# A change to a kernel

A Trainium2 kernel in raw Bass. Each change is traced through the code before it is run; then its result is given, and at the end why.

## The inputs

From the reference program:

~~~python
kernel_name = 'mk_gnn_ffn_d2_gnn_r32_0a91ad'
~~~

The reference program's inputs, by name, type and shape:

~~~text
x: float32 [3125, 256]
src: int32 [50000]
dst: int32 [50000]
edge_type_16: int32 [50000]
L0_gnn_W_self: float32 [3, 256, 256]
L0_gnn_W_neigh: float32 [3, 256, 256]
L0_gnn_bias: float32 [3, 256]
L0_ffn_gamma: float32 [256]
L0_ffn_beta: float32 [256]
L0_ffn_Wr: float32 [256, 8]
L0_ffn_br: float32 [8]
L0_ffn_W1: float32 [8, 256, 512]
L0_ffn_b1: float32 [8, 512]
L0_ffn_W2: float32 [8, 512, 256]
L0_ffn_b2: float32 [8, 256]
L1_gnn_relvectors: float32 [16, 256]
L1_gnn_w_ih: float32 [768, 256]
L1_gnn_w_hh: float32 [768, 256]
L1_gnn_b_ih: float32 [768]
L1_gnn_b_hh: float32 [768]
L1_ffn_gate_w: float32 [256, 16]
L1_ffn_gate_b: float32 [16]
L1_ffn_w1: float32 [16, 256, 512]
L1_ffn_b1: float32 [16, 512]
L1_ffn_w2: float32 [16, 512, 256]
L1_ffn_b2: float32 [16, 256]
L1_ffn_gamma: float32 [256]
L1_ffn_beta: float32 [256]
~~~

## The kernel

This version passes the check below. Parts that the changes do not touch are left out, as marked.

~~~python
from contextlib import ExitStack
import numpy as np
import concourse.bass as bass
from concourse import mybir
F32 = mybir.dt.float32
F16 = mybir.dt.float16
I32 = mybir.dt.int32
ALU = mybir.AluOpType
ACT = mybir.ActivationFunctionType
AX = mybir.AxisListType
P = 128
N_NODES = 3125
D = 256
KD = D // P
N_EDGES = 50000
N_REL = 16
NT = -(-N_NODES // P)
NP = NT * P
LAST = N_NODES - (NT - 1) * P
REL_ROW = -(-LAST // 32) * 32
EROWS = 80
ECOLS = N_EDGES // EROWS
BLOCK = 125
KB = ECOLS // BLOCK
# ... lines 25 to 29 left out
BANKS = 3
# ... lines 31 to 42 left out
LO_SCALE = 2048.0
# ... lines 44 to 62 left out
        def sem(name):
            self.held.append(self.nc.alloc_semaphore(tag + name))
            return self.held[-1]
        return sem
def at_start(k):
    return isinstance(k, int) and k == 0
def tile_loop(engine, step, n=2, ahead=0, behind=0):
    first = max(1, -(-behind // n))
# ... lines 71 to 80 left out
def early(t):
    return isinstance(t, int) and t < 0
def rows(t):
    return bass.ds(t * P, P)
def used_rows(t, whole=False):
    return slice(0, REL_ROW) if isinstance(t, int) and t == NT - 1 and not whole else slice(0, P)
def tile_of(a, t):
    return a[:, bass.ds(t, 1), :].rearrange("p a d -> p (a d)")
# ... lines 89 to 94 left out
def build_counts(nc, ins, cst, dr):
    with ExitStack() as ctx:
        sb = lambda n, s, d=F32: ctx.enter_context(nc.sbuf_tensor(n, s, d))
        sem = cst.semaphores.stage("graph_")
        pb = lambda n: ctx.enter_context(nc.psum_tensor(n, [P, BANK], F32))
# ... lines 100 to 102 left out
        at = 6 * ECOLS
# ... lines 104 to 115 left out
        first = sb("first", [EROWS, KB])
        block_no, block_i = sb("block_no", [P, WG]), sb("block_i", [P, WG], I32)
        inside, begin, begin_i = sb("inside", [P, WG]), sb("begin", [P, WG]), sb("begin_i", [P, WG], I32)
        key_row, key_place, key_rel, key_node = (sb(f"key_{n}", [P, NWIN], F16) for n in ("row", "place", "rel", "node"))
# ... lines 120 to 125 left out
        zeros = sb("zeros", [P, D])
# ... lines 127 to 132 left out
        ps = [pb(f"ps_counts{i}") for i in range(2 * BANKS)]
# ... lines 134 to 137 left out
        consts, slow_consts, zeroed, filled = sem("consts"), sem("slow_consts"), sem("zeroed"), sem("filled")
# ... lines 139 to 162 left out
        with nc.Block() as block:
            @block.sync
            def _(sp):
# ... lines 166 to 173 left out
                for g in range(WG):
                    sp.wait_ge(edges_loaded[g], 16)
# ... lines 176 to 183 stand in the diff
                    out, pattern, base=base, channel_multiplier=step, allow_small_or_imprecise_dtypes=True)
                nc.gpsimd.memset(tail[:], TAG + (NOWHERE << 16)).then_inc(padded, 1)
# ... lines 186 to 197 left out
                for g in range(WG):
                    pool.indirect_dma_start(rows_at[:, g, :], None, blocks, bass.IndirectOffsetOnAxis(
                        ap=block_i[:, g:g + 1], axis=0)).then_inc(rows_loaded[g], 16)
                for g in range(WG):
                    if g < 2:
                        pool.wait_ge(begin_ready, g + 1)
                    pool.indirect_dma_start(edges[:, g, :], None, dr.packed, bass.IndirectOffsetOnAxis(
                        ap=begin_i[:, g:g + 1], axis=0)).then_inc(edges_loaded[g], 16)
# ... lines 206 to 224 left out
            def _(dve):
# ... lines 226 to 288 left out
                def step(it, b):
                    dve.wait_ge(bank_done, it * BANKS + BANKS)
                    def one_hot(out, numbers, keys, n):
                        mine = keys[:, bass.ds(it * WSTEP, WSTEP)].rearrange("p (a j) -> p a j", a=BANKS)
                        return nc.vector.tensor_tensor(out, numbers[:, 0:n, :].unsqueeze(1).to_broadcast([P, BANKS, n, SUB]),
                                                       mine.unsqueeze(2).to_broadcast([P, BANKS, n, SUB]), ALU.is_equal)
                    one_hot(is_row[b][:], row_no, key_row, P)
                    one_hot(is_place[b][:], place_no, key_place, PLACES)
                    one_hot(is_rel[b][:, :, 0:N_REL, :], row_no, key_rel, N_REL)
                    one_hot(is_node[b][:], row_no, key_node, WIN).then_inc(hot, 1)
# ... lines 299 to 327 left out
                edge, node, tile_no, rel, row, u, low_u, key, node_key, tile_off = (x.bitcast(F32) for x in words_of[0:10])
# ... lines 329 to 470 left out
            def _(act):
                act.dma_start(raw[:, 2], ins["edge_type_16"].rearrange("(p e) -> p e", p=EROWS)).then_inc(edge_loaded, 16)
                nc.scalar.preload_act_table(ACT.Copy)
                act.sem_inc(moved, BANKS * 2)
                def step(it, b):
                    for a in range(BANKS):
                        act.wait_ge(bank_done, (it + 2) * BANKS + a + 1)
                        nc.scalar.copy(cst.counts[:, :, bass.ds((it * BANKS + a) * SUB * WIN, SUB * WIN)].rearrange("p s (j n) -> p s j n", j=SUB),
                                       ps[b * BANKS + a][:, 0:SUB * PLACES].rearrange("p (j s n) -> p s j n", j=SUB, n=WIN)).then_inc(moved, 1)
                steps(act, step, 0, STEPS - 1)
                step(STEPS - 1, 0)
# ... lines 482 to 506 left out
        sb = lambda n, s, d=F32: ctx.enter_context(nc.sbuf_tensor(tag + n, s, d))
        sem = cst.semaphores.stage(tag)
        weights, bias, w_loaded = cst.layer_weights, cst.layer_bias, cst.layer_loaded
        w_count = 16 * LAYER_LOADS * (layer + 1)
        B = 4
        h = cst.layer_rows[0:B]
        hn = [sb(f"hn{b}", [P, D])[:] for b in range(2)] if norm else h
# ... lines 514 to 516 left out
        small = [sb(f"small{b}", [P, 10]) for b in range(2)]
# ... lines 518 to 521 left out
        stored = [sem(f"stored{b}") for b in range(2)]
# ... lines 523 to 525 left out
        loop = lambda engine, step, ahead=3: tile_loop(engine, step, n=B, ahead=ahead, behind=2)
# ... lines 527 to 531 left out
                def step(k, b):
                    t = k * B + b
                    if not past(t + B):
                        sp.wait_ge(normed if norm else turned, t + 1)
                        load(t + B, b)
                    sp.wait_ge(own_ready, t + 1)
                    sp.dma_start(dr.own[rows(t), :], own[b % 2][:]).then_inc(stored[b % 2], 16)
# ... lines 539 to 626 left out
            def _(pool):
                def step(k, b):
                    t = k * 2 + b
                    pool.wait_ge(rest_ready, t + 1)
                    live = used_rows(t, norm)
                    nc.gpsimd.tensor_tensor(parts[live, bass.ds(t, 1), D:2 * D].rearrange("p a d -> p (a d)"),
                                            rest[b][live, :], cst.lo_scale[live, :], ALU.mult).then_inc(lo_ready, 1)
                tile_loop(pool, step)
def aggregate(nc, ins, cst, dr, tag, parts, target, relu=False, residual=None, mixture=None,
              next_layer=None):
    with ExitStack() as ctx:
        sb = lambda n, s, d=F32: ctx.enter_context(nc.sbuf_tensor(tag + n, s, d))
        pair = lambda n, s, d=F32: [sb(f"{n}{b}", s, d) for b in range(2)]
        bank = lambda n, s: [ctx.enter_context(nc.psum_tensor(tag + f"{n}{b}", s, F32)) for b in range(2)]
        sem = cst.semaphores.stage(tag)
        own, total, out = cst.layer_rows[0:2], pair("total", [P, D]), pair("out", [P, D])
        ps = bank("ps", [P, 2 * D])
        loaded = [sem(f"loaded{b}") for b in range(2)]
        stored = [sem(f"stored{b}") for b in range(2)]
        summed, taken, ready = sem("summed"), sem("taken"), sem("ready")
        if mixture is not None:
# ... lines 648 to 651 left out
            weights, bias, scale, shift = sb("router", [P, KD, E]), sb("bias", [P, E]), *cst.layer_rows[4:6]
# ... lines 653 to 659 left out
        loop = lambda engine, step: tile_loop(engine, step, ahead=2, behind=3 if mixture is not None else 0)
# ... lines 661 to 670 left out
                def step(k, b):
                    t = k * 2 + b
                    sp.wait_ge(ready, t + 1)
                    sp.dma_start(target[rows(t), :], out[b][:]).then_inc(stored[b], 16)
                    if not past(t + 2):
                        load(t + 2, b)
                    if mixture is not None and not early(t - 1):
                        store_tokens(t - 1, 1 - b)
# ... lines 679 to 732 left out
                def step(k, b):
                    t = k * 2 + b
                    if not early(t - 2):
                        copy_turned(t - 2, b)
                    for i in range(2):
                        act.wait_ge(var_ready[i], t + 1)
                        norm_root(nc, cst, stats[i][b]).then_inc(std_ready[i], 1)
# ... lines 740 to 799 left out
def score_rows(nc, cst, dr, tag, x, stats, E, router, router_bias, tokens, logit, beta):
    with ExitStack() as ctx:
        sb = lambda n, s, d=F32: ctx.enter_context(nc.sbuf_tensor(tag + n, s, d))
        bank = lambda n, s: [ctx.enter_context(nc.psum_tensor(tag + f"{n}{b}", s, F32)) for b in range(2)]
        sem = cst.semaphores.stage(tag)
        weights, bias = sb("router", [P, KD, E]), sb("bias", [P, E])
        dev, inv = sb("dev", [P, NT]), sb("inv", [P, NT])
        B = 4
# ... lines 808 to 811 left out
        w_loaded, std_ready, normed, kept, stored = sem("w_loaded"), sem("std_ready"), sem("normed"), sem("kept"), sem("stored")
        shift_loaded = sem("shift_loaded")
        turned, xT_ready, scored, logit_ready = sem("turned"), sem("xT_ready"), sem("scored"), sem("logit_ready")
        loop = lambda engine, step: tile_loop(engine, step, n=B, behind=B)
        with nc.Block() as block:
            @block.sync
            def _(sp):
                sp.dma_start(weights[:], router.rearrange("(k p) e -> p k e", p=P)).then_inc(w_loaded, 16)
                sp.dma_start(bias[:], router_bias.partition_broadcast(P)).then_inc(w_loaded, 16)
                sp.dma_start(shift[:], beta.partition_broadcast(P)).then_inc(shift_loaded, 16)
                def step(k, b):
# ... lines 823 to 829 stand in the diff
            def _(pe):
                pe.wait_ge(w_loaded, 32)
                def score(u, b):
                    pe.wait_ge(xT_ready, u + 1)
                    pe.wait_ge(logit_ready, u + 1)
                    for c in range(KD):
                        last = nc.tensor.matmul(ps_l[b][:, 0:E], xT[b][:, c, :], weights[:, c, :],
                                                start=c == 0, stop=c == KD - 1)
                    last.then_inc(scored, 1)
                def step(k, b):
                    t = k * B + b
                    pe.wait_ge(normed, t + 1)
                    for c in range(KD):
                        last = nc.tensor.transpose(ps_t[b % 2][:, c, :], xn[b][:, c * P:(c + 1) * P], cst.ident[:])
                    last.then_inc(turned, 1)
                    if not early(t - 1):
                        score(t - 1, (b + 1) % 2)
# ... lines 847 to 849 left out
            def _(act):
                nc.scalar.preload_act_table(ACT.Sqrt)
                nc.scalar.activation(dev[:], stats[:, :, 1], ACT.Sqrt, bias=cst.eps[:]).then_inc(std_ready, 1)
                def step(k, b):
                    t = k * B + b
                    act.wait_ge(turned, t + 1)
                    nc.scalar.copy(xT[b % 2][:], ps_t[b % 2][:]).then_inc(xT_ready, 1)
                    nc.scalar.copy(tile_of(tokens, t), xn[b][:]).then_inc(kept, 1)
                loop(act, step)
# ... lines 859 to 868 left out
                def step(k, b):
                    t = k * B + b
                    if not early(t - B):
                        dve.wait_ge(turned, t - B + 1)
                        dve.wait_ge(kept, t - B + 1)
                    nc.vector.tensor_scalar(xn[b][:], tile_of(x, t), stats[:, bass.ds(t, 1), 0], inv[:, bass.ds(t, 1)],
                                            ALU.subtract, ALU.mult).then_inc(normed, 1)
                    if not early(t - 2):
                        keep_logit(t - 2, b % 2)
# ... lines 878 to 881 left out
            def _(pool):
                pool.wait_ge(shift_loaded, 16)
                def step(k, b):
                    t = k * B + b
                    pool.wait_ge(normed, t + 1)
                    nc.gpsimd.tensor_tensor(tile_of(x, t), tile_of(x, t), shift[:], ALU.add)
                loop(pool, step)
def route(nc, cst, dr, tag, E, logit, plan, expert_weights):
    with ExitStack() as ctx:
        sb = lambda n, s, d=F32: ctx.enter_context(nc.sbuf_tensor(tag + n, s, d))
        sem = cst.semaphores.stage(tag)
        pb = lambda n, s: ctx.enter_context(nc.psum_tensor(tag + n, s, F32))
# ... lines 894 to 928 left out
        with nc.Block(no_gpsimd_drain=True) as block:
            @block.sync
            def _(sp):
                sp.dma_start(expert_weights.b1_rows[:], expert_weights.b1.rearrange("e (k p) -> (e k) p", p=P)).then_inc(
                    expert_weights.b1_loaded, 16)
                for b in range(expert_weights.buffers):
                    load_expert(sp, expert_weights, b, b)
                sp.wait_ge(weights_ready, 1)
                sp.dma_start(dr.tokens[:, D:D + 2].rearrange("(t p) c -> p t c", p=P), weight[:]).then_inc(weights_stored, 16)
            @block.scalar
            def _(act):
                nc.scalar.preload_act_table(ACT.Exp)
                act.wait_ge(gap_ready, 1)
                nc.scalar.activation(ratio[:], ratio[:], ACT.Exp).then_inc(exp_ready, 1)
# ... lines 943 to 1045 left out
            def _(pool):
# ... lines 1047 to 1058 left out
                for b in range(2):
                    pool.indirect_dma_start(expert_weights.fetched[:, b, :], None, dr.tokens, bass.IndirectOffsetOnAxis(
                        ap=plan.token[:, b:b + 1], axis=0)).then_inc(expert_weights.fetch_done[b], 16)
def open_experts(ctx, nc, cst, tag, experts, w1, w2, b1, buffers, shelf=()):
    weights = Weights()
    sb = lambda n, s: ctx.enter_context(nc.sbuf_tensor(tag + n, s, F32))
    sem = cst.semaphores.stage(tag)
    homes = list(shelf) + [sb(f"rows{b}", [P, KH * D])[:] for b in range(2 * buffers - len(shelf))]
    weights.up = [homes[2 * b].rearrange("p (k h) -> p k h", k=KD) for b in range(buffers)]
    weights.down = [homes[2 * b + 1].rearrange("p (k d) -> p k d", k=KH) for b in range(buffers)]
    weights.b1, weights.b1_rows, weights.b1_loaded = b1, sb("b1_rows", [experts * KH, P]), sem("b1_loaded")
    weights.fetched, weights.fetch_done = sb("fetched", [P, 2, D + 2]), [sem(f"fetch_done{b}") for b in range(2)]
    weights.loaded = [sem(f"w_loaded{b}") for b in range(buffers)]
    weights.w1, weights.w2, weights.buffers, weights.experts = w1, w2, buffers, experts
    return weights
def load_expert(sp, weights, e, b):
    sp.dma_start(weights.up[b], weights.w1[bass.ds(e, 1)].rearrange("a (k p) h -> p (a k) h", p=P)).then_inc(
# ... lines 1076 to 1082 stand in the diff
        pb = lambda n, s: ctx.enter_context(nc.psum_tensor(tag + n, s, F32))
        E, B = weights.experts, weights.buffers
        up, down, w_loaded = weights.up, weights.down, weights.loaded
        b1_rows, b1_loaded = weights.b1_rows, weights.b1_loaded
        b1_col = sb("b1_col", [P, E * KH])
        b2_all = sb("b2_all", [P, E, D])
# ... lines 1089 to 1095 stand in the diff
        part, weight = sb("part", [P, 2]), sb("weight", [P, plan.token.shape[1]])
        ps_x, ps_y, ps_b = pb("ps_x", [P, KD, P]), pb("ps_y", [P, BANK]), pb("ps_b", [P, BANK])
        ps_h = [pb(f"ps_h{c}", [P, BANK]) for c in range(KH)]
# ... lines 1099 to 1105 stand in the diff
            _, (start, end) = nc.values_load_multi_w_load_instructions(
                plan.bounds[0:1, bass.ds(e, 1), :].rearrange("p e c -> p (e c)"), engines=[engine.engine],
# ... lines 1108 to 1113 left out
        with nc.Block(no_gpsimd_drain=True) as block:
            @block.sync
            def _(sp):
                def pass_tiles(e):
                    _, end = bounds(sp, e)
                    sp.wait_ge(y_ready, end + 1)
                sp.dma_start(b2_all[:], b2.partition_broadcast(P)).then_inc(b2_loaded, 16)
                with sp.Fori(0, E // B - 1) as k:
                    for b in range(B):
                        pass_tiles(k * B + b)
                        load_expert(sp, weights, k * B + (b + B), b)
            @block.gpsimd
            def _(pool):
                total = pool.value_load(plan.bounds[0:1, E - 1, 1:2], min_val=1, max_val=most)
                pool.sem_inc(y_free, 2)
                def fetch(k, b):
                    pool.wait_ge(fetch_done[b], k * 16 + 16)
                    pool.sem_inc(fetch_ready, 1)
                    pool.wait_ge(index_ready, k * 2 + (b + 1))
                    pool.wait_ge(x_ready, k * 2 + (b + 1))
                    pool.sem_inc(fetch_begun, 1)
# ... lines 1135 to 1149 stand in the diff
                    fetch(1, b)
                    store(0, b)
                pairs = nc.s_assert_within((total + 1) // 2 + 1, 3, most // 2 + 2,
                                           skip_runtime_bounds_check_because="an expert has a tile")
                with pool.Fori(2, pairs) as k:
# ... lines 1155 to 1162 stand in the diff
                pe.wait_ge(b1_loaded, 16)
                nc.tensor.transpose(ps_b[:, 0:E * KH], b1_rows[:], cst.ident[0:E * KH, 0:E * KH]).then_inc(b1_turned, 1)
# ... lines 1165 to 1170 left out
                def step(e, k, b, start, end):
                    with pe.Fori(start, end) as q:
# ... lines 1173 to 1180 left out
                        pe.wait_ge(y_taken, q + 1)
# ... lines 1182 to 1194 left out
                def step(e, k, b, start, end):
                    with act.Fori(start, end) as q:
                        for c in range(KH):
                            act.wait_ge(h_ready, q * KH + (c + 1))
                            nc.scalar.activation(hT[:, c, :], ps_h[c][:, 0:P], function,
                                                 bias=b1_col[:, bass.ds(e * KH + c, 1)]).then_inc(hT_ready, 1)
                        act.wait_ge(fetch_ready, q + 3)
                        act.wait_ge(x_turned, q + 2)
                        nc.scalar.copy(x[:], fetched[:, bass.ds(q % 2, 1), 0:D].rearrange("p a d -> p (a d)")).then_inc(
                            x_ready, 1)
                expert_loop(act, step)
            @block.vector
            def _(dve):
                dve.sem_inc(y_ready, 1)
                dve.sem_inc(y_taken, 1)
                def weigh(q, b):
                    pair = fetched[:, bass.ds(b, 1), D:D + 2].rearrange("p a d -> p (a d)")
# ... lines 1212 to 1225 left out
                def step(e, k, b, start, end):
                    with dve.Fori(start, end) as q:
# ... lines 1228 to 1230 left out
                        nc.vector.tensor_copy(index[:, bass.ds(q % 2, 1)], plan.token[:, bass.ds(q + 4, 1)])
                        weigh(q + 2, q % 2).then_inc(index_ready, 1)
                        dve.wait_ge(y_product, q + 1)
                        dve.wait_ge(y_free, q + 1)
                        nc.vector.tensor_copy(row[:, bass.ds(q % 2, 1)], plan.row[:, bass.ds(q, 1)]).then_inc(row_ready, 1)
                        mine = y[:, bass.ds(q % 2, 1), :].rearrange("p a d -> p (a d)")
                        nc.vector.tensor_tensor(mine, ps_y[:, 0:D], b2_all[:, bass.ds(e, 1), :].rearrange("p a d -> p (a d)"),
                                                ALU.add).then_inc(y_taken, 1)
                        dve.drain()
# ... lines 1240 to 1251 stand in the diff
    with ExitStack() as ctx:
        tag = "relate_"
        sb = lambda n, s, d=F32: ctx.enter_context(nc.sbuf_tensor(tag + n, s, d))
# ... lines 1255 to 1262 stand in the diff
        got = [sem(f"got{b}") for b in range(B)]
# ... lines 1264 to 1269 left out
        loop = lambda engine, step: tile_loop(engine, step, n=B, ahead=2, behind=2)
# ... lines 1271 to 1278 left out
        with nc.Block() as block:
# ... lines 1280 to 1294 stand in the diff
                for b in range(B):
# ... lines 1296 to 1301 stand in the diff
                    sp.wait_ge(hn_stored[b], 16 * uses(b))
                    sp.wait_ge(red_stored[b], 16 * uses(b))
            @block.gpsimd
            def _(pool):
                nc.gpsimd.memset(parts[REL_ROW:P, NT - 1, :], 0.0).then_inc(cleared, 1)
            @block.tensor
            def _(pe):
                def source(s):
# ... lines 1310 to 1322 left out
                def step(t, k, b, bank):
                    if isinstance(t, int) and t < HEAD:
                        return
                    pe.wait_ge(red_ready, t - HEAD + 1 if isinstance(t, int) and t < HEAD + 2 else t - 1)
                    for s in range(NT):
                        last = nc.tensor.matmul(ps[bank][:], cst.counts[:, s, bass.ds(t * P, P)], parts[:, s, :],
                                                start=s == 0, stop=s == NT - 1)
                    last.then_inc(summed, 1)
                sums_loop(pe, step)
            @block.scalar
            def _(act):
                nc.scalar.preload_act_table(ACT.Sqrt)
                def split(u, b):
                    act.wait_ge(normed, u + 1)
                    live = used_rows(u)
                    nc.scalar.copy(tile_of(parts, u)[live, 0:D], hn[b % 2][live, :]).then_inc(hi_ready, 1)
                def low(u, b):
                    act.wait_ge(rest_ready, u + 1)
                    live = used_rows(u)
                    nc.scalar.activation(tile_of(parts, u)[live, D:2 * D], rest[b % 2][live, :], ACT.Copy,
                                         scale=LO_SCALE).then_inc(lo_ready, 1)
                def step(k, b):
                    t = k * B + b
                    if not early(t - 1):
                        split(t - 1, b + 1)
                    if not early(t - 2):
                        low(t - 2, b)
                    act.wait_ge(var_ready, t + 1)
                    norm_root(nc, cst, small[b % 2]).then_inc(std_ready, 1)
# ... lines 1352 to 1360 left out
                nc.scalar.activation(parts[rels, NT - 1, D:2 * D], rest[0][rels, :], ACT.Copy,
# ... lines 1362 to 1371 stand in the diff
                    nc.vector.reciprocal(small[b][:, 9:10], small[b][:, 8:9]).then_inc(inverted, 1)
                def remain(u, b):
                    dve.wait_ge(hi_ready, u + 1)
                    if not early(u - 2):
                        dve.wait_ge(lo_ready, u - 1)
                    nc.vector.tensor_tensor(rest[b][:], hn[b][:], tile_of(parts, u)[:, 0:D], ALU.subtract).then_inc(rest_ready, 1)
                def step(k, b):
                    t = k * B + b
# ... lines 1380 to 1401 stand in the diff
                remain(NT - 1, d)
                dve.wait_ge(v_hi_ready, 1)
                dve.wait_ge(v_loaded, 16)
                nc.vector.tensor_tensor(rest[0][rels, :], vectors[rels, :], parts[rels, NT - 1, 0:D],
                                        ALU.subtract).then_inc(v_rest_ready, 1)
                def keep_sums(t, k, b, bank):
# ... lines 1408 to 1416 stand in the diff
def finish(nc, cst, dr, tag, base, gamma, output):
    with ExitStack() as ctx:
        sb = lambda n, s, d=F32: ctx.enter_context(nc.sbuf_tensor(tag + n, s, d))
# ... lines 1420 to 1426 stand in the diff
        stored = [sem(f"stored{b}") for b in range(2)]
        var_ready, std_ready = sem("var_ready"), sem("std_ready")
        inverted, centred, ready = sem("inverted"), sem("centred"), sem("ready")
        loop = lambda engine, step: tile_loop(engine, step, n=B, ahead=2, behind=2)
        buffer = lambda k, b: (k * 2 + b // 2, b % 2)
        with nc.Block() as block:
# ... lines 1433 to 1442 stand in the diff
                    if past(t + 1):
                        sp.dma_start(output[t * P:N_NODES, :], out[b % 2][0:LAST, :]).then_inc(stored[b % 2], 16)
                    else:
                        sp.dma_start(output[rows(t), :], out[b % 2][:]).then_inc(stored[b % 2], 16)
                for b in range(B):
                    load(b, b)
                    if b == 0:
                        sp.dma_start(scale[:], gamma.partition_broadcast(P)).then_inc(w_loaded, 16)
                tile_loop(sp, step, n=B, ahead=B, behind=2)
                for b in range(2):
                    sp.wait_ge(stored[b], 16 * uses(b))
            @block.scalar
            def _(act):
                nc.scalar.preload_act_table(ACT.Sqrt)
                def step(k, b):
                    act.wait_ge(var_ready, k * B + b + 1)
                    norm_root(nc, cst, small[b % 2]).then_inc(std_ready, 1)
# ... lines 1460 to 1467 stand in the diff
                    nc.vector.reciprocal(small[b][:, 9:10], small[b][:, 8:9]).then_inc(inverted, 1)
                def last_of(u, use, b):
                    if not early(u - 2):
                        dve.wait_ge(stored[b], use * 16)
                    nc.vector.scalar_tensor_tensor(out[b][:], normal[b][:], small[b][:, 9:10], tile_of(base, u), ALU.mult,
                                                   ALU.add).then_inc(ready, 1)
                def step(k, b):
                    t = k * B + b
# ... lines 1476 to 1488 stand in the diff
                        last_of(t - 1, before_use, before_d)
                loop(dve, step)
# ... lines 1491 to 1497 stand in the diff
    for i, n in enumerate(("L1_gnn_w_ih", "L1_gnn_w_hh")):
        sp.dma_start(w_rows[:, i], ins[n].rearrange("(g p) d -> p g d", p=P)).then_inc(cst.gru_rows_loaded, 16)
def gru(nc, ins, cst, dr, w_rows, sums, states, source, result, stats):
    G = 3 * D
    GC = G // P
    with ExitStack() as ctx:
        sb = lambda n, s, d=F32: ctx.enter_context(nc.sbuf_tensor("gru_" + n, s, d))
        sem = cst.semaphores.stage("gru_")
        pb = lambda n, s: ctx.enter_context(nc.psum_tensor("gru_" + n, s, F32))
        B = 4
        wT = sb("wT", [P, 2, KD, G])
# ... lines 1509 to 1515 stand in the diff
        hidden = [sb(f"hidden{b}", [P, D]) for b in range(2)]
# ... lines 1517 to 1519 left out
        taken = [sb(f"taken{b}", [P, D]) for b in range(2)]
# ... lines 1521 to 1527 left out
        w_banks = [a[:].rearrange("p i c d -> p (i c d)") for a in ps_t] + [a[:] for a in ps_g]
# ... lines 1529 to 1535 stand in the diff
        loop = lambda engine, step: tile_loop(engine, step, n=B, ahead=1)
        with nc.Block() as block:
            @block.sync
            def _(sp):
                for i, n in enumerate(("L1_gnn_b_ih", "L1_gnn_b_hh")):
                    sp.dma_start(bias[:, i], ins[n].partition_broadcast(P)).then_inc(b_loaded, 16)
                def step(k, b):
                    t = k * B + b
                    if not at_start(k):
# ... lines 1545 to 1551 stand in the diff
                pe.wait_ge(cst.gru_rows_loaded, 32)
                for n in range(2 * GC):
# ... lines 1554 to 1556 left out
                    for c in range(KD):
                        last = nc.tensor.transpose(w_banks[n % len(w_banks)][:, c * P:(c + 1) * P],
                                                   w_rows[:, i, g, c * P:(c + 1) * P], cst.ident[:])
                    last.then_inc(w_turned, 1)
# ... lines 1561 to 1567 stand in the diff
                    last.then_inc(turned, 1)
                def step(k, b):
# ... lines 1570 to 1573 left out
                    if not (at_start(k) and b < 2):
# ... lines 1575 to 1595 left out
                def step(k, b):
                    t, d = k * B + b, b % 2
                    if not past(t + 1):
                        if not (at_start(k) and b == 0):
                            act.wait_ge(product, t)
                        copy_turned(t + 1, 1 - d)
                    act.wait_ge(pre_ready, t + 1)
                    nc.scalar.activation(gate[d][:], pre[d][:], ACT.Sigmoid).then_inc(gate_ready, 1)
                    act.wait_ge(cand_ready, t + 1)
                    nc.scalar.activation(new[d][:], cand[d][:], ACT.Tanh).then_inc(new_ready, 1)
# ... lines 1606 to 1608 left out
            def _(dve):
# ... lines 1610 to 1627 left out
                def step(k, b):
# ... lines 1629 to 1634 left out
                    dve.sem_inc(pre_ready, 1)
                    if not (at_start(k) and b == 0):
# ... lines 1637 to 1655 stand in the diff
    dr.tokens = scratch("tokens", NP, D + 2)
    with ExitStack() as ctx:
        sb = lambda n, s, d=F32: ctx.enter_context(nc.sbuf_tensor(n, s, d))
        cst = Resident()
        cst.semaphores = Semaphores(nc)
        cst.ident, cst.ones, cst.before = sb("ident", [P, P]), sb("ones", [P, P]), sb("before", [P, P])
        cst.eps = sb("eps", [P, 1])
        w_rows = sb("gru_rows", [P, 2, 3 * KD, D])
        with ExitStack() as graph:
            gb = lambda n, s, d=F32: graph.enter_context(nc.sbuf_tensor(n, s, d))
            cst.counts = gb("counts", [P, NT, NP], F16)
# ... lines 1667 to 1669 left out
            if True:
                cst.layer_weights = w_rows[:, 0, 0:2 * KD, :].rearrange("p (k c) d -> p k (c d)", k=KD)
                cst.layer_bias = w_rows[:, 0, 2 * KD, :]
                cst.layer_rows = [w_rows[:, 1, i, :] for i in range(3 * KD)]
                cst.lo_scale = cst.layer_rows[5]
# ... lines 1675 to 1681 stand in the diff
                        aggregate(nc, ins, cst, dr, f"agg{layer}_", parts, targets[layer], relu=not last,
                                  residual=dr.x0 if last else None, next_layer=None if last else layer + 1,
                                  mixture=(E0, ins["L0_ffn_Wr"], ins["L0_ffn_br"], ins["L0_ffn_gamma"], ins["L0_ffn_beta"],
                                           logit0) if last else None)
            def plan_for(stack, tag, experts):
                pb = lambda n, s, d=F32: stack.enter_context(nc.sbuf_tensor(tag + n, s, d))
                plan = Plan()
                plan.bounds = pb("bounds", [1, experts, 2], I32)
                plan.token, plan.row = (pb(n, [P, max_tiles(experts) + 6], I32) for n in ("token", "row"))
                plan.first, plan.second = (pb(n, [P, max_tiles(experts) + 6]) for n in ("first", "second"))
                return plan
            with ExitStack() as mix:
                plan = plan_for(mix, "mix0_", E0)
                cst.semaphores.clear()
                with ExitStack() as matrices:
                    weights = open_experts(matrices, nc, cst, "experts0_", E0, ins["L0_ffn_W1"], ins["L0_ffn_W2"],
# ... lines 1698 to 1702 left out
                cst.gru_rows_loaded = cst.semaphores.stage("gru_rows_")("loaded")
                with nc.sbuf_tensor("parts_rel", [P, NT, 2 * D], F16) as parts:
# ... lines 1705 to 1708 left out
        with ExitStack() as mix:
            plan = plan_for(mix, "mix1_", E1)
            tokens = mix.enter_context(nc.sbuf_tensor("tokens1", [P, NT, D], F32))
# ... lines 1712 to 1715 left out
            weights = open_experts(mix, nc, cst, "experts1_", E1, ins["L1_ffn_w1"], ins["L1_ffn_w2"], ins["L1_ffn_b1"], 4)
# ... lines 1717 to 1721 left out
def kernel(**inputs):
# ... lines 1723 to 1726 left out
    for name, value in inputs.items():
        a = np.ascontiguousarray(value)
        arrays[f"in_{name}"] = a
        ins[name] = nc.dram_tensor(f"in_{name}", a.shape, mybir.dt.from_np(a.dtype), kind="ExternalInput").ap()
# ... lines 1731 to 1734 left out
~~~

## The check

Each version is built for the chip and then run in the instruction-level simulator with its race detector on. The run must end, and the outputs must be finite and agree with the reference within bounds. A version can fail by a data race, a semaphore race, a deadlock, NaN or inf, wrong values, a read of memory that it has not written, or a refusal by the build. The simulator fills memory that was never written with NaN and refuses most reads of bytes that still belong to an earlier tile.

## Change 1, to the kernel above

~~~diff
--- before.py
+++ after.py
@@ -176,8 +176,10 @@
                 sp.dma_start(dr.x0[0:N_NODES, :], ins["x"]).then_inc(filled, 16)
                 sp.dma_start(dr.x0[N_NODES:NP, :], zeros[0:NP - N_NODES, :]).then_inc(filled, 16)
                 for total in (dr.x1, dr.mixed):
-                    sp.dma_start(total[NP:NP + P, :], zeros[:]).then_inc(filled, 16)
-                sp.wait_ge(filled, 16 * 4)
+                    sp.dma_start(total[0][NP:NP + P, :], zeros[:]).then_inc(filled, 16)
+                    for t in range(NT + 1):
+                        sp.dma_start(total[1][rows(t), :], zeros[:]).then_inc(filled, 16)
+                sp.wait_ge(filled, 16 * (4 + 2 * (NT + 1)))
             @block.gpsimd
             def _(pool):
                 iota = lambda out, pattern, base=0, step=0: nc.gpsimd.iota(
@@ -823,7 +825,7 @@
                     t = k * B + b
                     sp.wait_ge(kept, t + 1)
                     sp.dma_start(dr.tokens[rows(t), 0:D], tile_of(tokens, t)).then_inc(stored, 16)
-                    sp.dma_start(dr.mixed[rows(t), :], tile_of(tokens, t)).then_inc(stored, 16)
+                    sp.dma_start(dr.mixed[0][rows(t), :], tile_of(tokens, t)).then_inc(stored, 16)
                 loop(sp, step)
                 sp.wait_ge(stored, 32 * NT)
             @block.tensor
@@ -1076,7 +1078,7 @@
         weights.loaded[b], 16)
     sp.dma_start(weights.down[b], weights.w2[bass.ds(e, 1)].rearrange("a (k p) d -> p (a k) d", p=P)).then_inc(
         weights.loaded[b], 16)
-def run_experts(nc, cst, dr, tag, weights, b2, function, plan, total_rows):
+def run_experts(nc, cst, dr, tag, weights, b2, function, plan, totals):
     with ExitStack() as ctx:
         sb = lambda n, s, d=F32: ctx.enter_context(nc.sbuf_tensor(tag + n, s, d))
         sem = cst.semaphores.stage(tag)
@@ -1089,7 +1091,7 @@
         fetched, fetch_done = weights.fetched, weights.fetch_done
         x, x_ready = sb("x", [P, D]), sem("x_ready")
         index_ready, fetch_begun, fetch_ready = sem("index_ready"), sem("fetch_begun"), sem("fetch_ready")
-        index, row = (sb(n, [P, 2], I32) for n in ("index", "row"))
+        index, row = sb("index", [P, 2], I32), sb("row", [P, 3], I32)
         xT = sb("xT", [P, KD, P])
         hT = sb("hT", [P, KH, P])
         y = sb("y", [P, 2, D])
@@ -1099,7 +1101,8 @@
         b1_turned, b2_loaded = sem("b1_turned"), sem("b2_loaded")
         x_turned, xT_ready = sem("x_turned"), sem("xT_ready")
         h_ready, hT_ready, y_product, y_ready = sem("h_ready"), sem("hT_ready"), sem("y_product"), sem("y_ready")
-        y_stored, y_free, y_taken = sem("y_stored"), sem("y_free"), sem("y_taken")
+        y_stored = [sem(f"y_stored{b}") for b in range(2)]
+        y_free, y_taken = sem("y_free"), sem("y_taken")
         row_ready, store_begun = sem("row_ready"), sem("store_begun")
         most = max_tiles(E)
         def bounds(engine, e):
@@ -1135,15 +1138,14 @@
                     pool.indirect_dma_start(fetched[:, b, :], None, dr.tokens, bass.IndirectOffsetOnAxis(
                         ap=index[:, b:b + 1], axis=0)).then_inc(fetch_done[b], 16)
                 def store(k, b):
-                    first = isinstance(k, int) and k == 0 and b == 0
-                    if not first:
-                        pool.wait_ge(y_stored, k * 32 + b * 16)
+                    if not at_start(k):
+                        pool.wait_ge(y_stored[b], k * 16)
                         pool.sem_inc(y_free, 1)
                     pool.wait_ge(row_ready, k * 2 + (b + 1))
                     pool.wait_ge(y_ready, k * 2 + (b + 2))
                     pool.sem_inc(store_begun, 1)
-                    pool.indirect_dma_start(total_rows, bass.IndirectOffsetOnAxis(ap=row[:, b:b + 1], axis=0), y[:, b, :],
-                                            None, compute_op=ALU.add).then_inc(y_stored, 16)
+                    pool.indirect_dma_start(totals[b], bass.IndirectOffsetOnAxis(ap=row[:, b:b + 1], axis=0), y[:, b, :],
+                                            None, compute_op=ALU.add).then_inc(y_stored[b], 16)
                 for b in range(2):
                     fetch(0, b)
                 for b in range(2):
@@ -1155,8 +1157,8 @@
                     for b in range(2):
                         fetch(k, b)
                         store(k - 1, b)
-                pool.wait_ge(y_stored, pairs * 32 - 32)
                 for b in range(2):
+                    pool.wait_ge(y_stored[b], pairs * 16 - 16)
                     pool.wait_ge(fetch_done[b], pairs * 16 + 16)
             @block.tensor
             def _(pe):
@@ -1240,12 +1242,13 @@
                         nc.vector.tensor_scalar(mine, mine, weight[:, bass.ds(q, 1)], None, ALU.mult).then_inc(y_ready, 1)
                 expert_loop(dve, step)
                 total = dve.value_load(plan.bounds[0:1, E - 1, 1:2], min_val=1, max_val=most)
-                dve.wait_ge(store_begun, total + 0)
-                nc.vector.tensor_copy(row[:, bass.ds(total % 2, 1)], plan.row[:, bass.ds(total, 1)]).then_inc(row_ready, 1)
-                dve.sem_inc(y_ready, 1)
                 dve.wait_ge(fetch_begun, total + 2)
                 dve.sem_inc(index_ready, 1)
                 dve.sem_inc(x_ready, 1)
+                dve.wait_ge(store_begun, total + 0)
+                dve.wait_ge(y_free, total + total % 2)
+                nc.vector.tensor_copy(row[:, bass.ds(2 - total % 2, 1)], plan.row[:, bass.ds(total, 1)]).then_inc(row_ready, 1)
+                dve.sem_inc(y_ready, 1)
 def relate(nc, ins, cst, dr, parts, w_rows):
     rels = slice(REL_ROW, REL_ROW + N_REL)
     HEAD = 8
@@ -1255,8 +1258,9 @@
         pair = lambda n, s, d=F32: [sb(f"{n}{b}", s, d) for b in range(2)]
         sem = cst.semaphores.stage(tag)
         B = 4
-        x = [w_rows[:, 0, b, :] for b in range(B)]
-        total, red, small = pair("total", [P, D]), pair("red", [P, D]), pair("small", [P, 10])
+        x = [[w_rows[:, i, b, :] for i in range(2)] for b in range(B)]
+        mixed, taken = pair("mixed", [P, D]), sem("taken")
+        red, small = pair("red", [P, D]), pair("small", [P, 10])
         hn, rest = pair("hn", [P, D]), pair("rest", [P, D])
         vectors = sb("vectors", [P, D])
         ps = [ctx.enter_context(nc.psum_tensor(tag + f"ps{b}", [P, 2 * D], F32)) for b in range(HEAD)]
@@ -1280,15 +1284,18 @@
             @block.sync
             def _(sp):
                 def load(t, b):
-                    sp.dma_start(x[b], dr.x1[rows(t), :]).then_inc(got[b], 16)
+                    for i in range(2):
+                        sp.dma_start(x[b][i], dr.x1[i][rows(t), :]).then_inc(got[b], 16)
                 def store_normed(u, b):
                     sp.wait_ge(normed, u + 1)
                     sp.dma_start(dr.hn[rows(u), :], hn[b % 2][:]).then_inc(hn_stored[b % 2], 16)
                 def step(k, b):
                     t = k * B + b
-                    store_normed(t, b)
+                    sp.wait_ge(taken, t + 1)
                     if not past(t + B):
                         load(t + B, b)
+                    if not early(t - 1):
+                        store_normed(t - 1, b + 1)
                 def store_sums(t, k, b, bank):
                     sp.wait_ge(red_ready, t + 1)
                     sp.dma_start(dr.red[rows(t), :], red[b][:]).then_inc(red_stored[b], 16)
@@ -1296,6 +1303,7 @@
                     load(b, b)
                 sp.dma_start(vectors[rels, :], ins["L1_gnn_relvectors"]).then_inc(v_loaded, 16)
                 tile_loop(sp, step, n=B, ahead=B, behind=2)
+                store_normed(NT - 1, NT - 1)
                 load_gru_rows(sp, ins, cst, w_rows)
                 sums_loop(sp, store_sums)
                 for b in range(2):
@@ -1362,10 +1370,10 @@
                                      scale=LO_SCALE).then_inc(rels_ready, 1)
             @block.vector
             def _(dve):
-                def norm_of(u, use, b, at):
+                def norm_of(u, use, b):
                     if not early(u - 2):
                         dve.wait_ge(hn_stored[b], use * 16)
-                    nc.vector.tensor_scalar(hn[b][:], x[at], small[b][:, 6:7], small[b][:, 9:10], ALU.subtract,
+                    nc.vector.tensor_scalar(hn[b][:], mixed[b][:], small[b][:, 6:7], small[b][:, 9:10], ALU.subtract,
                                             ALU.mult).then_inc(normed, 1)
                 def inverse_of(u, b):
                     dve.wait_ge(std_ready, u + 1)
@@ -1380,22 +1388,24 @@
                     use, d = buffer(k, b)
                     behind = not early(t - 1)
                     before_use, before_d = buffer(k, b - 1) if b > 0 else buffer(k - 1, B - 1)
-                    dve.wait_ge(got[b], k * 16 + 16)
-                    nc.vector.bn_stats(small[d][:, 0:6], x[b])
+                    dve.wait_ge(got[b], k * 32 + 32)
+                    nc.vector.tensor_tensor(mixed[d][:], x[b][0], x[b][1], ALU.add).then_inc(taken, 1)
                     if behind:
                         inverse_of(t - 1, before_d)
                     if not early(t - 2):
                         remain(t - 2, d)
                     if behind:
                         dve.wait_ge(inverted, t)
-                        norm_of(t - 1, before_use, before_d, b - 1)
+                        norm_of(t - 1, before_use, before_d)
+                    dve.wait_ge(taken, t + 1)
+                    nc.vector.bn_stats(small[d][:, 0:6], mixed[d][:])
                     dve.drain()
                     nc.vector.bn_aggr(small[d][:, 6:8], small[d][:, 0:6]).then_inc(var_ready, 1)
                 loop(dve, step)
                 u, use, d = NT - 1, (NT - 1) // 2, (NT - 1) % 2
                 inverse_of(u, d)
                 dve.drain()
-                norm_of(u, use, d, (NT - 1) % B)
+                norm_of(u, use, d)
                 remain(NT - 2, 1 - d)
                 dve.drain()
                 dve.wait_ge(cleared, 1)
@@ -1408,9 +1418,9 @@
                     dve.wait_ge(summed, t + 1)
                     if not early(t - 2):
                         dve.wait_ge(red_stored[b], k * 16)
-                    nc.vector.tensor_copy(total[b][:], ps[bank][:, 0:D])
-                    dve.drain()
-                    nc.vector.scalar_tensor_tensor(red[b][:], ps[bank][:, D:2 * D], 1.0 / LO_SCALE, total[b][:], ALU.mult,
+                    nc.vector.tensor_copy(mixed[b][:], ps[bank][:, 0:D])
+                    dve.drain()
+                    nc.vector.scalar_tensor_tensor(red[b][:], ps[bank][:, D:2 * D], 1.0 / LO_SCALE, mixed[b][:], ALU.mult,
                                                    ALU.add).then_inc(red_ready, 1)
                 dve.drain()
                 sums_loop(dve, keep_sums)
@@ -1420,7 +1430,8 @@
         pair = lambda n, s, d=F32: [sb(f"{n}{b}", s, d) for b in range(2)]
         sem = cst.semaphores.stage(tag)
         B = 4
-        mixed = [sb(f"mixed{b}", [P, D]) for b in range(B)]
+        x = [[sb(f"x{b}_{i}", [P, D]) for i in range(2)] for b in range(B)]
+        mixed, taken = pair("mixed", [P, D]), sem("taken")
         out, small = pair("out", [P, D]), pair("small", [P, 10])
         normal, scale, w_loaded = pair("normal", [P, D]), sb("gamma", [P, D]), sem("w_loaded")
         got = [sem(f"got{b}") for b in range(B)]
@@ -1433,10 +1444,11 @@
             @block.sync
             def _(sp):
                 def load(t, b):
-                    sp.dma_start(mixed[b][:], dr.mixed[rows(t), :]).then_inc(got[b], 16)
+                    for i in range(2):
+                        sp.dma_start(x[b][i][:], dr.mixed[i][rows(t), :]).then_inc(got[b], 16)
                 def step(k, b):
                     t = k * B + b
-                    sp.wait_ge(centred, t + 1)
+                    sp.wait_ge(taken, t + 1)
                     if not past(t + B):
                         load(t + B, b)
                     sp.wait_ge(ready, t + 1)
@@ -1460,8 +1472,8 @@
                 loop(act, step)
             @block.vector
             def _(dve):
-                def norm_of(u, b, at):
-                    nc.vector.scalar_tensor_tensor(normal[b][:], mixed[at][:], small[b][:, 6:7], scale[:], ALU.subtract,
+                def norm_of(u, b):
+                    nc.vector.scalar_tensor_tensor(normal[b][:], mixed[b][:], small[b][:, 6:7], scale[:], ALU.subtract,
                                                    ALU.mult).then_inc(centred, 1)
                 def inverse_of(u, b):
                     dve.wait_ge(std_ready, u + 1)
@@ -1476,13 +1488,15 @@
                     d = b % 2
                     behind = not early(t - 1)
                     before_use, before_d = buffer(k, b - 1) if b > 0 else buffer(k - 1, B - 1)
-                    dve.wait_ge(got[b], k * 16 + 16)
-                    nc.vector.bn_stats(small[d][:, 0:6], mixed[b][:])
+                    dve.wait_ge(got[b], k * 32 + 32)
+                    nc.vector.tensor_tensor(mixed[d][:], x[b][0][:], x[b][1][:], ALU.add).then_inc(taken, 1)
                     if behind:
                         if early(t - 2):
                             dve.wait_ge(w_loaded, 16)
                         inverse_of(t - 1, before_d)
-                        norm_of(t - 1, before_d, b - 1)
+                        norm_of(t - 1, before_d)
+                    dve.wait_ge(taken, t + 1)
+                    nc.vector.bn_stats(small[d][:, 0:6], mixed[d][:])
                     dve.drain()
                     nc.vector.bn_aggr(small[d][:, 6:8], small[d][:, 0:6]).then_inc(var_ready, 1)
                     if behind:
@@ -1491,7 +1505,7 @@
                 u, use, d = NT - 1, (NT - 1) // 2, (NT - 1) % 2
                 inverse_of(u, d)
                 dve.drain()
-                norm_of(u, d, (NT - 1) % B)
+                norm_of(u, d)
                 dve.drain()
                 last_of(u, use, d)
 def load_gru_rows(sp, ins, cst, w_rows):
@@ -1509,7 +1523,8 @@
         bias = sb("bias", [P, 2, G])
         both = sb("both", [P, 2 * D])
         x = [[sb(f"x{b}_{i}", [P, D]) for i in range(2)] for b in range(B)]
-        before = [sb(f"before{b}", [P, D]) for b in range(B)]
+        before, other = ([sb(f"{n}{b}", [P, D]) for b in range(B)] for n in ("before", "other"))
+        before_ready = sem("before_ready")
         xT = [sb(f"xT{b}", [P, 2, KD, P]) for b in range(2)]
         pre = [sb(f"pre{b}", [P, 2 * D]) for b in range(2)]
         gate = [sb(f"gate{b}", [P, 2 * D]) for b in range(2)]
@@ -1529,7 +1544,7 @@
         def chunk(n):
             i, g = n // GC, n % GC
             return wT[:, i, :, g * P:(g + 1) * P], w_banks[n % len(w_banks)][:, 0:D].rearrange("p (c d) -> p c d", c=KD)
-        loaded = [sem(f"loaded{b}") for b in range(B)]
+        loaded, added = ([sem(f"{n}{b}") for b in range(B)] for n in ("loaded", "added"))
         turned, xT_ready, product = sem("turned"), sem("xT_ready"), sem("product")
         pre_ready, gate_ready, cand_ready, new_ready, used = (sem("pre_ready"), sem("gate_ready"), sem("cand_ready"),
                                                              sem("new_ready"), sem("used"))
@@ -1545,7 +1560,8 @@
                         sp.wait_ge(used, t - (B - 1))
                     sp.dma_start(x[b][0][:], sums[rows(t), :]).then_inc(loaded[b], 16)
                     sp.dma_start(x[b][1][:], states[rows(t), :]).then_inc(loaded[b], 16)
-                    sp.dma_start(before[b][:], source[rows(t), :]).then_inc(loaded[b], 16)
+                    sp.dma_start(before[b][:], source[0][rows(t), :]).then_inc(added[b], 16)
+                    sp.dma_start(other[b][:], source[1][rows(t), :]).then_inc(added[b], 16)
                 loop(sp, step)
             @block.tensor
             def _(pe):
@@ -1561,7 +1577,7 @@
                 for done in w_ready:
                     pe.wait_ge(done, GC)
                 def turn(b, loads):
-                    pe.wait_ge(loaded[b], loads * 48)
+                    pe.wait_ge(loaded[b], loads * 32)
                     for i in range(2):
                         for c in range(KD):
                             last = nc.tensor.transpose(ps_t[b % 2][:, i, c, :], x[b][i][:, c * P:(c + 1) * P], cst.ident[:])
@@ -1637,19 +1653,28 @@
                         finish(t - 1, 1 - d)
                     dve.wait_ge(gate_ready, t + 1)
                     nc.vector.tensor_tensor(hidden[d][:], hidden[d][:], gate[d][:, 0:D], ALU.mult)
-                    dve.wait_ge(loaded[b], (k + 1) * 48)
+                    dve.wait_ge(loaded[b], (k + 1) * 32)
                     nc.vector.tensor_tensor(kept[d][:], gate[d][:, D:2 * D], x[b][1][:], ALU.mult)
                     dve.drain()
                     nc.vector.tensor_tensor(cand[d][:], cand[d][:], hidden[d][:], ALU.add).then_inc(cand_ready, 1)
                     nc.vector.tensor_scalar(taken[d][:], gate[d][:, D:2 * D], -1.0, 1.0, ALU.mult, ALU.add)
+                    dve.wait_ge(before_ready, t + 1)
                     nc.vector.tensor_tensor(kept[d][:], kept[d][:], before[b][:], ALU.add).then_inc(used, 1)
                 loop(dve, step)
                 dve.drain()
                 finish(NT - 1, (NT - 1) % 2)
+            @block.gpsimd
+            def _(pool):
+                def step(k, b):
+                    t = k * B + b
+                    pool.wait_ge(added[b], k * 32 + 32)
+                    nc.gpsimd.tensor_tensor(before[b][:], before[b][:], other[b][:], ALU.add).then_inc(before_ready, 1)
+                loop(pool, step)
 def four_blocks(nc, ins, out):
     scratch = lambda n, r, c=D: nc.dram_tensor(n, [r, c], F32, kind="Internal").ap()
     dr = Scratch()
-    dr.x0, dr.x1, dr.mixed = scratch("x0", NP), scratch("x1", NP + P), scratch("mixed", NP + P)
+    dr.x0 = scratch("x0", NP)
+    dr.x1, dr.mixed = ([scratch(f"{n}{b}", NP + P) for b in range(2)] for n in ("x1_", "mixed_"))
     dr.h1, dr.h2 = scratch("h1", NP), scratch("h2", NP)
     dr.own, dr.hn, dr.red = scratch("own", NP), scratch("hn", NP), scratch("red", NP)
     dr.packed = nc.dram_tensor("packed", [N_EDGES + 2 * P, 1], I32, kind="Internal").ap()
@@ -1675,7 +1700,7 @@
                 cst.layer_loaded = cst.semaphores.stage("layer_")("loaded")
                 build_counts(nc, ins, cst, dr)
                 with nc.sbuf_tensor("parts", [P, NT, 2 * D], F16) as parts:
-                    sources, targets = (dr.x0, dr.h1, dr.h2), (dr.h1, dr.h2, dr.x1)
+                    sources, targets = (dr.x0, dr.h1, dr.h2), (dr.h1, dr.h2, dr.x1[0])
                     for layer in range(LAYERS):
                         project(nc, ins, cst, dr, layer, sources[layer], parts)
                         last = layer == LAYERS - 1
~~~

### Trace

1. The hunks, in diff order.
   - build_counts: zero fills of `dr.x1`/`dr.mixed` become fills of pairs, and the `filled` target changes.
   - score_rows: the token copy goes to `dr.mixed[0]`.
   - run_experts: takes `totals`, `row` becomes `[P, 3]`, `y_stored` is a pair, `store` alternates totals, the final waits change, and the DVE epilogue is reordered.
   - relate: `x[b][i]` lies in `w_rows`, with new `mixed` and `taken`. SP stores one tile later, `got` counts 32, and `mixed` replaces `total` in `keep_sums`.
   - finish: `x` pairs, `mixed` pair, `taken`.
   - gru: `other`, `added`, `before_ready`, a Pool block, and `loaded` counted by 32.
   - four_blocks: DRAM pairs, with target `dr.x1[0]`.

2. Fill. NT = 25, NP = 3200. There are 2 DMAs for x0, and each pair takes 1 + 26, so 2 + 54 = 56. The wait is 4 + 2·26 = 56. `total[1]` gets rows 0..3327, which is all of NP + P. `total[0]` gets its dump rows here. Its first 3200 rows come from aggregate's `target[rows(t), :]` (x1) or from score_rows (mixed). Every byte that an accumulate reads is written, and both halves sum to the old value.

3. Scatter order. Can two accumulates meet in one tensor? Store q = 2k + b goes to `totals[b]` after `pool.wait_ge(y_stored[b], k * 16)`, so all k earlier stores of that parity have landed. The Trainium skill's DMA page says accumulates on the same bytes need the earlier one's semaphore, and this wait supplies it. Stores 0 and 1 may overlap, but in different tensors. Each semaphore has one DMA in flight.

4. `y_free` counts. It starts at 2, and store q ≥ 2 adds one after its wait, giving q + 1.
   - DVE tile q waits `q + 1`. Tiles 0 and 1 pass.
   - Tile 2 needs 3, from store 2 after `y_stored[0]` ≥ 16, so y[0] and row[0] are free.
   - Tile 7 needs 8, from store 7 (k = 3) after `y_stored[1]` ≥ 48, so stores 1, 3 and 5 have landed.

5. Does this new dependence form a cycle? Store q lies behind fetch q + 2 in Pool's order. That fetch needs `index_ready` and `x_ready` at q + 3. DVE raises `index_ready` in step q before its `y_free` wait. ACT raises `x_ready` in step q after `h_ready`, `fetch_ready` q + 3 and `x_turned` q + 2. Pool signals `fetch_ready` before it waits for `x_ready`. PE's printed wait `y_taken, q + 1` is met by DVE step q - 1 plus the initial 1. Store q - 1 needs `y_ready` q + 1, met by DVE step q - 1. The prologues and PE's transposes are left out; no printed line ahead of store q's `y_free` increment needs DVE's later part of step q. No cycle appears.

6. Epilogue, T odd, say 7: pairs = 5, fetches 0..9, stores 0..7.
   - DVE waits `fetch_begun` 9 (fetches 0..8) and raises `index_ready` and `x_ready`, which lets fetch 9 go.
   - `store_begun` 7 is reached by store 6, whose `y_ready` 8 is real. Store 7 then raises `y_free` to 8 after `y_stored[1]` ≥ 48.
   - DVE's `total + total % 2` = 8 passes, and it writes column 2 - 1 = 1, whose reader store 5 has landed.
   - Store 7 needs `row_ready` 8 and `y_ready` 9; both arrive.
   
   The old order would have put the `y_free` wait ahead of fetch 9; the move avoids that.

7. T even, say 8: pairs = 5, fetches 0..9, stores 0..7. `fetch_begun` 10 is reached. `y_free` ends at 2 + 6 = 8, and the wait is 8. The row copy goes to column 2, which no store reads; width 3 covers it. Final waits are pairs·16 - 16 = 64, four stores per parity, which matches. For T = 7 they are also 64. Could the `y_ready` `sem_inc` satisfy store T - 1 early? `store_begun` total has already been awaited, so it could not.

8. relate loads. `w_rows` is [P, 2, 6, D], so i < 2 and b < 4 are inside. `got[b]` receives two DMAs per use, and DVE waits 32, 64, ... . The reload follows `taken` ≥ t + 1, after both reads. `load_gru_rows` comes after SP has awaited `taken` 25, so the x area is dead by then.

9. relate on DVE. Step t adds into `mixed[d]`. Its previous reader `norm_of(t - 2)` ran in step t - 1 before that step's drain. `bn_stats` reads it after `taken` ≥ t + 1, a completion increment. `norm_of(t - 1)` reads `mixed[before_d]`, awaited one step earlier. `small[d]` columns 6:8 are rewritten by `bn_aggr` after `norm_of(t - 2)`. `keep_sums` reuses `mixed[b]` only after `dve.drain()`.

10. relate stores. For u = t - 1, b + 1 has the parity of u. DVE step 5 runs `norm_of(4)`, needing `hn_stored[0]` ≥ 32: stores 0 and 2, from SP steps 1 and 3, which need `normed` 3 at most. At the end, SP step 24 stores 23 and `store_normed(24, 24)` uses hn[0]. Before it, `norm_of(24)` waits 12·16, reached by store 22. The totals are 13 and 12 stores, all 25 tiles.

11. finish. SP step t waits `taken` t + 1, loads t + 4, then waits `ready` t + 1 from DVE step t + 1, whose input was loaded at step t - 3. WAR on `mixed[d]` closes as in step 9. `last_of(t - 1)` still follows the drain after `norm_of`. The last tile's `inverse_of`, drain, `norm_of` chain keeps its order. `centred` has no remaining printed waiter, which is harmless. Growth is 6 KiB, and `counts`, 160,000 bytes, belongs to the closed `graph` stack.

12. gru. Loads of x give 32 per use; `turn` and DVE wait 32·uses. `added[b]` gives 32, and Pool waits `k * 32 + 32`. Pool adds SBUF to SBUF in place, legal for that engine. DVE waits `before_ready` t + 1 before reading. SP reloads before/other after `used` ≥ t - 3: at t = 4 this is 1, so tile 0's reads of these buffers have finished, Pool's read of `other[0]` included by transitivity. `loop` covers tiles 0..24 on Pool as on DVE.

13. Call sites of `run_experts`, `gru` and `finish` are partly left out. The callees index pairs, and `dr.x1`/`dr.mixed` are now pairs. The printed aggregate target uses `dr.x1[0]`. The expression `2 - total % 2` has values 1 or 2, within the width of 3; whether the builder accepts that form cannot be read here.

14. Weighing. No fault survives. The riskiest access is the epilogue's row write for odd T, closed by `dve.wait_ge(y_free, total + total % 2)` with `index_ready` and `x_ready` raised beforehand. Residual risk lies in unprinted prologues and builder range checks. The forecast is that the version passes.

Verdict before the run: it passes the check (chance of passing: 87 in 100).

### Result

The version passed the check. It also gave the right result on a Trainium2 chip.

## Why change 1 passed

A near version deadlocked:

~~~text
DeadlockException: Deadlock detected!
simulate(): machine quiescent with 5 timeline(s) still parked — deadlock:
  Core 0: PL waits for DVE, DVE waits for PL.
  The program has branches, so an instruction said to be still to come may never run.
  Core 0: PL is stuck at I-5975 (EventSemaphore, just before kernel.py:1138): experts0_index_ready (Sem118) is 55 and must be >= 56. DVE I-6629 (EventSemaphore, just after kernel.py:1247) would add 1, but comes 6 instructions after I-11625, where DVE is stuck.
[cut]
~~~

From that version to this one:

~~~diff
--- before.py
+++ after.py
@@ -1243,11 +1243,11 @@
                 expert_loop(dve, step)
                 total = dve.value_load(plan.bounds[0:1, E - 1, 1:2], min_val=1, max_val=most)
+                dve.wait_ge(fetch_begun, total + 2)
+                dve.sem_inc(index_ready, 1)
+                dve.sem_inc(x_ready, 1)
                 dve.wait_ge(store_begun, total + 0)
                 dve.wait_ge(y_free, total + total % 2)
                 nc.vector.tensor_copy(row[:, bass.ds(2 - total % 2, 1)], plan.row[:, bass.ds(total, 1)]).then_inc(row_ready, 1)
                 dve.sem_inc(y_ready, 1)
-                dve.wait_ge(fetch_begun, total + 2)
-                dve.sem_inc(index_ready, 1)
-                dve.sem_inc(x_ready, 1)
 def relate(nc, ins, cst, dr, parts, w_rows):
     rels = slice(REL_ROW, REL_ROW + N_REL)
~~~

The easiest place to break is the DVE epilogue for an odd tile count. Pool runs `fetch(k, b)` before `store(k - 1, b)`, so fetch T + 2 stands before store T. That fetch waits for `index_ready` at T + 3, and only the epilogue's `dve.sem_inc(index_ready, 1)` supplies the last unit. The new `dve.wait_ge(y_free, total + total % 2)` needs T + 1 for odd T, and that unit comes from store T. The increments must therefore precede this wait.

The near version put them after it. Its message has Pool at `experts0_index_ready` 55, needing 56. With `k * 2 + (b + 1)` that is fetch 55 (k = 27, b = 1). Taking two prologue increments (left out), T is 53. DVE then needs `y_free` 54, but stores 2 to 52 have raised it only to 53, and store 53 lies behind fetch 55. The stuck DVE instruction is likely the `y_free` wait; `store_begun` 53 is met by store 52.

In this version `dve.wait_ge(fetch_begun, total + 2)` is met by fetches 0 to 54, the increments follow, fetch 55 passes, and store 53 frees column 1. For even T the fetches need no extra unit, and the row goes to column 2. The rule, that an increment must not sit behind a wait that depends on it, comes from the code and the message.

The trace in hindsight. Steps 5 and 6 decided it. Step 6 ran the odd count 7 and placed fetch 9 before store 7, the same shape as 53 in the message, and said that a `y_free` wait ahead of fetch 9 was what the move avoids. Step 5 rested partly on left-out prologues and the transposes on PE. Step 13 left open the unseen call sites and whether the builder takes `2 - total % 2`; the pass settles both for this build. Even T was traced by hand in step 7; no printed message shows an even count.

To carry over. When a kernel gains a wait in the epilogue after an expert loop, run an odd and an even trip count and check that every increment the other engine needs before meeting that wait is issued ahead of it.
